# A change to a kernel

A Trainium2 kernel in raw Bass. Each change is traced through the code before it is run; then its result is given, and at the end why.

## The inputs

From the reference program:

~~~python
kernel_name = 'mk_recurrent_d1_jaxref_r8_c8ed87'
_drawn_inputs = setup_inputs
def setup_inputs(seed: int=0):
    np.random.seed(seed)
    _w = jnp.asarray
    def _L0_attn_setup():
        import jax, jax.numpy as jnp
        import numpy as np
        EMBED = 512
        H = 32
        KV = 8
        D = EMBED // H
        REP = H // KV
        def _rope(t, cos, sin):
            t = t.reshape(*t.shape[:-1], 2, D // 2)
            t1, t2 = (t[..., 0, :], t[..., 1, :])
            return jnp.concatenate([t1 * cos - t2 * sin, t1 * sin + t2 * cos], axis=-1)
        key = jax.random.key(seed)
        ks = jax.random.split(key, 7)
        B, S = (1, 256)
        x = jax.random.normal(ks[0], (B, S, EMBED), dtype=jnp.float32)
        wq = jax.random.normal(ks[1], (EMBED, EMBED), dtype=jnp.float32) * 0.02
        bq = jax.random.normal(ks[2], (EMBED,), dtype=jnp.float32) * 0.02
        wk = jax.random.normal(ks[3], (EMBED, KV * D), dtype=jnp.float32) * 0.02
        bk = jax.random.normal(ks[4], (KV * D,), dtype=jnp.float32) * 0.02
        wv = jax.random.normal(ks[5], (EMBED, KV * D), dtype=jnp.float32) * 0.02
        bv = jax.random.normal(ks[6], (KV * D,), dtype=jnp.float32) * 0.02
        return {'x': x, 'wq': wq, 'bq': bq, 'wk': wk, 'bk': bk, 'wv': wv, 'bv': bv}
    _L0_attn_in = _L0_attn_setup()
    def _L0_ffn_setup():
        import jax, jax.numpy as jnp
        import numpy as np
        C_CLAMP = 0.5
        EPS = 1e-06
        key = jax.random.key(seed)
        ks = jax.random.split(key, 6)
        B_, S, D, O, R, E = (4, 256, 512, 512, 16, 8)
        x = jax.random.normal(ks[0], (B_, S, D), dtype=jnp.float32)
        W = jax.random.normal(ks[1], (O, D), dtype=jnp.float32) * (1.0 / np.sqrt(D))
        b = jax.random.normal(ks[2], (O,), dtype=jnp.float32) * 0.01
        A = jax.random.normal(ks[3], (E, D, R), dtype=jnp.float32) * (1.0 / np.sqrt(D))
        Bm = jax.random.normal(ks[4], (E, R, O), dtype=jnp.float32) * (1.0 / np.sqrt(R))
        p_scores = jax.random.uniform(ks[5], (E,), dtype=jnp.float32)
        return {'x': x, 'W': W, 'b': b, 'A': A, 'B': Bm, 'p_scores': p_scores}
    _L0_ffn_in = _L0_ffn_setup()
    _d = {'L0_attn_x': _L0_attn_in['x'], 'L0_attn_wq': _L0_attn_in['wq'], 'L0_attn_bq': _L0_attn_in['bq'], 'L0_attn_wk': _L0_attn_in['wk'], 'L0_attn_bk': _L0_attn_in['bk'], 'L0_attn_wv': _L0_attn_in['wv'], 'L0_attn_bv': _L0_attn_in['bv'], 'L0_ffn_W': _L0_ffn_in['W'], 'L0_ffn_b': _L0_ffn_in['b'], 'L0_ffn_A': _L0_ffn_in['A'], 'L0_ffn_B': _L0_ffn_in['B'], 'L0_ffn_p_scores': _L0_ffn_in['p_scores']}
    _x0 = _d['L0_attn_x']
    _d['L0_attn_x'] = jax.random.normal(jax.random.fold_in(jax.random.key(seed), 1), (1, 1024, 512), dtype=_x0.dtype)
    del _x0
    return _d
def setup_inputs(seed=0):
    import zlib
    import numpy as np
    out = dict(_drawn_inputs(seed))
    spreads = {}
    factors = {'L0_attn_wq': 8.0,
     'L0_attn_bq': 8.0,
     'L0_attn_wk': 8.0,
     'L0_attn_bk': 8.0,
     'L0_attn_wv': 4.183,
     'L0_ffn_W': 2.852,
     'L0_ffn_b': 25.559,
     'L0_ffn_A': 5.79,
     'L0_ffn_B': 5.755,
     'L0_ffn_p_scores': 8.0,
     'L0_attn_bv': 4.493}
    for name, (base, spread) in spreads.items():
        noise = np.random.default_rng([zlib.crc32(name.encode()), seed]).standard_normal(out[name].shape)
        drawn = base * np.exp(spread * noise) if base else spread * noise
        out[name] = jnp.asarray(drawn.astype(out[name].dtype))
    for name, factor in factors.items():
        out[name] = (out[name] * factor).astype(out[name].dtype)
    return out
~~~

## The kernel

This version passes the check below. Parts that the changes do not touch are left out, as marked.

~~~python
from contextlib import ExitStack
import numpy as np
import concourse.bass as bass
from concourse import mybir
from concourse.alu_op_type import AluOpType as ALU
F32 = mybir.dt.float32
BF16 = mybir.dt.bfloat16
F32R = mybir.dt.float32r
ACT = mybir.ActivationFunctionType
AX = mybir.AxisListType
P = 128
S = 1024
E = 512
H, KV = 32, 8
D = E // H
REP = H // KV
NT = S // P
NE = E // P
HALF = S // 2
TH = NT // 2
CHUNKS = H // KV
RANK = 128
PARTS, PART_BUFS, FIRST = 2, 3, 3
Q_SLOTS = (0, 0, 1)
K_SLOTS = (0, 1, 0)
ROWS = 64
KR = D * len(Q_SLOTS)
KM = KR + 2
SLOT_DMAS = 2 * len(Q_SLOTS)
VC = 32
PB = 4
ROW_ORDER = [j // 2 + (D // 2) * (j % 2) for j in range(D)]
PARTNER = [i ^ 4 for i in range(32)]
C_CLAMP, EPS_LN, EPS_M = 0.5, 1e-5, 1e-6
PJ = ([("xT", t, "act") for t in range(4)]
      + [("k", 0, "dve"), ("xT", 4, "act"), ("xT", 5, "act"), ("q", (0, 0), "dve"), ("xT", 6, "act"), ("xT", 7, "act"),
         ("k", 1, "dve"), ("q", (0, 1), "dve")]
# ... lines 38 to 46 stand in the diff
        PJ += [("m", _i, "act")] + ([("m", _i + 1, "act")] if _i == 2 else [])
    PJ += [(_kind, _i, "act" if (_kind, _i) == ("u", 1) else "dve")]
    if (_kind, _i) == ("z", 0):
        PJ += [("max0", 0, "act")]
PJ_AT = {(kind, i): n for n, (kind, i, _) in enumerate(PJ)}
def emptied(n):
    who = PJ[n][2]
    return who, sum(w == who for _, _, w in PJ[:n + 1])
ST_PER, SM_PER = 66, 66
MAX1_AT, MAX0_AT = 9, 41
OUT1_AT, OUT0_AT = 18, 50
LOWEST = -3.0e38
BURST, LAG = 3, 2
BURSTS = -(-REP * NT // BURST)
BLOCKS = 2 + 3 * (NT - 2) // 2
CUTS = ((0, 0, 384), (0, 384, HALF), (1, 0, 256), (1, 256, HALF))
assert BLOCKS == BURSTS
def st_score(g, s, h):
    i = 4 * s + h
    return ST_PER * g + i + (i >= MAX1_AT) + (i >= MAX0_AT)
def st_max1(g):
    return ST_PER * g + MAX1_AT
def st_max0(g):
    return ST_PER * g + MAX0_AT + 1
def block_parts(b):
    if b in (0, BLOCKS - 1):
        return [(0 if b == 0 else NT - 1, 0, HALF)]
    two, third = (b - 1) // 3, (b - 1) % 3
    return [(1 + 2 * two + kt, a, z) for kt, a, z in ((CUTS[0],), CUTS[1:3], CUTS[3:])[third]]
def blocks_through(g, s):
    kt = s % NT
    return 2 * BLOCKS * g + BLOCKS * (s // NT) + (1 + (3 * kt + 1) // 2 if kt < NT - 1 else BLOCKS)
def sm_base(g):
    return 64 + SM_PER * g
def sm_score(g, j):
    return sm_base(g) + j + (1 if j >= OUT1_AT else 0) + (1 if j >= OUT0_AT else 0)
def sm_out1(g):
    return sm_base(g) + OUT1_AT
def sm_out0(g):
    return sm_base(g) + OUT0_AT + 1
LAST = KV - 1
PAIRED = (0, 2, 1, 3)
LAST_RING, LAST_MAX1 = 4, 8
BANK_C, BANK_Z, BANK_M = 2, (3, 0), 1
LAST_BANK_M = (4, "out1", 5, 6, "out0", 7, "tail")
SPLITS = {4: ((0, 1), (2,)), 5: ((3, 4), ()), 6: ((5, 6), (7, 8, 9))}
PIECE_U, PIECE_B = 2 * NE, 2 * NE + 1
PART_PAIRS = ((0, 0), (0, 1), (1, 0))
LATE_UNITS = {0: [(4, 0), (4, 1), (4, 2)], 1: [(4, 3), (4, NE), (5, 0)], 2: [(5, 1), (5, 2), (5, 3)],
              3: [(5, NE), (6, 0), (6, 1)], 4: [(6, 2), (6, 3), (6, NE)], 5: [(7, 0), (7, 1), (7, 2)],
              6: [(7, 3), (7, NE)]}
def last_score(s, k):
    i = 4 * s + k
    return i + (i >= LAST_MAX1)
def last_values(s):
    return 2 * BLOCKS * LAST + (s // 2 + 1 if s < 2 * NT - 2 else s - NT + 2)
def build(nc, x, wq, wk, wv, biases, bv, wT, b, A, B, p_sc, cosT, sinT, ident, identb, ones, out):
    ctx = ExitStack()
    with ctx:
        def sb(name, shape, dt=F32):
            return ctx.enter_context(nc.sbuf_tensor(name, shape, dt))
        def sem(name):
            return ctx.enter_context(nc.semaphore(name))
        with nc.sbuf_tensor("x_high_parts", [P, 2 * NE * HALF], F32R) as x_high_parts:
            pass
        x_sb = sb("x_sb", [P, NT, E])
        n_parts = PART_BUFS * PARTS * HALF
        wq_at = 2 * S + 4 * HALF
        with nc.sbuf_tensor("in_front_of_wq", [P, wq_at], F32):
            with nc.sbuf_tensor("wq_high", [P, NE, E], F32R) as wq_high:
                pass
        arena = sb("arena", [P, n_parts + 2 * HALF * 2 + NE * E + 2 * S])
        probs = arena[:, 0:PB * REP * HALF].rearrange("p (b h n) -> p b h n", b=PB, h=REP)
        def piece(start, *shape):
            letters = "abcd"[:len(shape)]
            return arena[:, start:start + int(np.prod(shape))].rearrange(
                f"p ({' '.join(letters)}) -> p {' '.join(letters)}", **dict(zip(letters, shape)))
# ... lines 124 to 270 left out
        halves = [(kind, i) for kind, i, _ in PJ if kind in "kq"]
# ... lines 272 to 294 left out
        def _(sp):
# ... lines 296 to 318 left out
            def low_rows():
                for n in (0, *range(2, len(halves))):
# ... lines 321 to 332 left out
            first_rows(halves.index(("q", (0, 0))), 0)
            for n, (kind, i) in enumerate(halves):
# ... lines 335 to 338 left out
                if n == len(halves) - 2:
# ... lines 340 to 400 left out
        def _(pool):
# ... lines 402 to 438 left out
                pool.wait_ge(sin_mul, n + 1)
                pool.tensor_tensor(rotated_at(n), rotated_at(n), swp[:, n % 2, :], ALU.add).then_inc(rotated, 1)
            def low_part(n):
                pool.wait_ge(part1, n + 1)
                pool.tensor_tensor(part(n, 1), rotated_at(n), part(n, 0).bitcast(F32),
                                   ALU.subtract).then_inc(part2, 1)
            def low_of_tokens(hh):
                pool.wait_ge(x_high_done, hh + 1)
                for c in range(NE):
                    pool.tensor_tensor(x_low[:, hh, c, :], xT[:, hh, c, :], x_high[:, hh, c, :].bitcast(F32),
                                       ALU.subtract).then_inc((x_low0_done, x_low1_done)[hh], 1)
            def maxima(half, count, filled, emptied_by):
                if count <= 2:
                    pool.wait_ge(sm_free, filled)
                else:
                    pool.wait_ge(max_both, filled)
                if emptied_by is not None:
                    pool.wait_ge(*emptied_by)
                pool.tensor_tensor(maxp[:, half, 0:16], row_top[:, half, :], consts[:, 3:4].broadcast_to((P, 16)),
                                   ALU.add).then_inc(max_hi, 1)
                pool.wait_ge(max_hi, count)
                pool.tensor_tensor(maxp[:, half, 16:32], row_top[:, half, :], maxp[:, half, 0:16],
                                   ALU.subtract).then_inc(max_parts, 1)
            rope_sum(0)
            for n in range(len(halves) - 2):
                low_part(n)
                if (halves[n]) == ("k", 1):
                    pool.tensor_tensor(difference, rotated_at(0), rotated_at(n), ALU.subtract).then_inc(diff_done, 1)
                if halves[n] == ("q", (0, 1)):
                    pool.wait_ge(pj_full, PJ_AT["rows of d", 0] + 1)
                    pool.wait_ge(wq_put, 2 * CHUNKS)
                    low_columns(2)
                    low_columns(3)
                    pool.wait_ge(a_high_done, 1)
                    pool.tensor_tensor(a_low[:, :, :], A_sb[:, :, :], a_high.bitcast(F32),
                                       ALU.subtract).then_inc(a_low_done, 1)
                    pool.wait_ge(pj_full, PJ_AT["q", (1, 0)] + 1)
                    low_of_tokens(0)
                if halves[n] == ("q", (1, 0)):
                    pool.wait_ge(pj_full, PJ_AT["q", (1, 1)] + 1)
                    low_of_tokens(1)
                if halves[n] == ("q", (1, 1)):
                    for k, c in enumerate((0, 1)):
                        pool.wait_ge(wT_high_done, 3 + k)
                        pool.tensor_tensor(by_columns(wT_low_parts[:, c, :]), by_columns(wT_sb[:, c, :]),
                                           wT_high(c).bitcast(F32), ALU.subtract).then_inc(wT_low_pool, 1)
                    pool.wait_ge(b_high_done, 1)
                    pool.tensor_tensor(b_low[:, :], B_sb[:, :], b_high[:, :].bitcast(F32),
                                       ALU.subtract).then_inc(b_low_done, 1)
                if halves[n] == ("q", (2, 0)):
                    maxima(0, 1, 32, None)
                if n < len(halves) - 3:
                    rope_sum(n + 1)
                if (halves[n]) == ("k", 1):
                    pool.wait_ge(diff_hi, 1)
                    pool.tensor_tensor(difference_part(1), difference, difference_part(0).bitcast(F32),
                                       ALU.subtract).then_inc(diff_lo, 1)
            def split(n):
                rope_sum(n)
                low_part(n)
            def gamma(t):
                pool.wait_ge(norm_done, 2 * t + (3 if t == 2 else 2))
                pool.tensor_tensor(gam[:, t, :], norms[:, t, :], consts[:, 1:2].broadcast_to((P, 2)),
                                   ALU.pow).then_inc(pow_step, 1)
                pool.wait_ge(pow_step, 4 * t + 1)
                pool.tensor_scalar(gam[:, t, 1:2], gam[:, t, 1:2], EPS_M, None, ALU.add).then_inc(pow_step, 1)
                pool.wait_ge(pow_step, 4 * t + 2)
                pool.tensor_tensor(gam[:, t, 1:2], gam[:, t, 1:2], consts[:, 2:3], ALU.pow).then_inc(pow_step, 1)
                pool.wait_ge(pow_step, 4 * t + 3)
                pool.tensor_tensor(gam[:, t, 0:1], gam[:, t, 0:1], gam[:, t, 1:2], ALU.mult).then_inc(pow_step, 1)
                pool.wait_ge(pow_step, 4 * t + 4)
                pool.tensor_scalar(gam[:, t, 0:1], gam[:, t, 0:1], C_CLAMP, 1.0, ALU.mult,
                                   ALU.min).then_inc(gamma_done, 1)
            def group_values(g):
                cols = slice(g * D, (g + 1) * D)
                if g >= 2:
                    pool.wait_ge(pv_done, 2 * BLOCKS * (g - 1))
                pool.tensor_tensor(vg[:, g % 2, :, 0:D], v_sb[:, :, cols],
# ... lines 517 to 524 stand in the diff
            maxima(1, 2, 64, None)
            def first_sum(t):
                pool.wait_ge(gamma_done, t + 1)
                pool.wait_ge(pj_act, emptied(PJ_AT["m", t])[1])
                pool.tensor_scalar(m_sb[:, t % 3, :], m_sb[:, t % 3, :], gam[:, t, 0:1], None,
                                   ALU.mult).then_inc(m_scaled, 1)
                pool.wait_ge(m_scaled, {2: 1, 3: 3}[t])
                pool.tensor_tensor(z_sb[:, t, :], z_sb[:, t, :], m_sb[:, t % 3, :], ALU.add).then_inc(gate_in, 1)
            def first_gate(t):
                pool.wait_ge(gate_tanh, t + 1)
                pool.tensor_scalar(m_sb[:, t % 3, :], m_sb[:, t % 3, :], 1.0, None, ALU.add).then_inc(m_scaled, 1)
                pool.wait_ge(m_scaled, {1: 2, 2: 4, 3: 5}[t])
                pool.tensor_tensor(z_sb[:, t, :], z_sb[:, t, :], m_sb[:, t % 3, :], ALU.mult).then_inc(gate_done, 1)
            gamma(2)
            first_sum(2)
            first_gate(1)
            gamma(3)
            first_sum(3)
            first_gate(2)
            def scale_turned(n, to):
                came = turned.rearrange("p (t h c) -> p t h c", t=TH, h=REP)
                sums = rsum[:, :].rearrange("p (t h) -> p t h", t=TH)
                pool.wait_ge(turned_out, n + 1)
                pool.tensor_tensor(sums, came[:, :, :, D], consts[:, 2:3].unsqueeze(2).broadcast_to((P, TH, REP)),
                                   ALU.pow).then_inc(sums_inv, 1)
                pool.wait_ge(sums_inv, n + 1)
                pool.tensor_tensor(to.rearrange("p t (h d) -> p t h d", h=REP), came[:, :, :, 0:D],
                                   sums.unsqueeze(3).broadcast_to((P, TH, REP, D)), ALU.mult).then_inc(heads_scaled, 1)
            def finish(g, half, n, gate_at):
                pool.wait_ge(heads_scaled, 2 * g + half + 1)
                cols = bass.ds(g * (REP * D), REP * D)
                ts = slice(half * TH, (half + 1) * TH)
                pool.tensor_tensor(gated[:, :, :], scaled[:, :, :], gate_at[:, :, cols],
                                   ALU.mult).then_inc(heads_gated, 1)
                pool.wait_ge(heads_gated, n + 1)
                pool.tensor_tensor(x_sb[:, ts, cols], x_sb[:, ts, cols], gated[:, :, :],
                                   ALU.add).then_inc(group_done, 1)
            def split_late(n):
                if n < NE:
                    pool.tensor_copy(late_part(n, 0), x_high[:, 1, n, :]).then_inc(late_high, 1)
                    pool.tensor_copy(late_part(n, 1), x_low[:, 1, n, :]).then_inc(late_low, 1)
                    return
                if n == NE:
                    pool.wait_ge(ffn_in, 80)
                pool.tensor_copy(late_part(n, 0), late_piece(n)).then_inc(late_high, 1)
                pool.wait_ge(late_high, n + 1)
                pool.tensor_tensor(late_part(n, 1), late_piece(n), late_part(n, 0).bitcast(F32),
                                   ALU.subtract).then_inc(late_low, 1)
            def step(g, first=False):
                early, later = SPLITS.get(g, ((), ()))
                if not first:
                    group_values(g)
                    if early:
                        pool.wait_ge(pv_done, 2 * BLOCKS * g)
                    for n in early:
                        split_late(n)
                    scale_turned(2 * g - 1, late_heads[:, :, (g - 1) * (REP * D):g * (REP * D)])
                maxima(0, 2 * g + 3, 2 * g + 1,
                       (pj_full, PJ_AT["max0", 0] + 1) if first else (st_full, st_max0(g - 1) + 1))
                if first:
                    first_gate(3)
                for n in later:
                    split_late(n)
                scale_turned(2 * g, scaled[:, :, :])
                if first:
                    pool.wait_ge(gate_done, TH)
                    for t in range(TH):
                        pool.wait_ge(x_in[t], 32)
                finish(g, 0, g, z_sb)
                maxima(1, 2 * g + 4, 2 * g + 2, (st_full, st_max1(g) + 1))
            step(0, first=True)
            for g in range(1, LAST):
                step(g)
            def add_late(t):
                pool.wait_ge(gate_done, t + 1)
                pool.wait_ge(x_in[t], 32)
                held = late_heads[:, t - TH, 0:LATE]
                pool.tensor_tensor(held, held, late_gate[:, t - TH, 0:LATE], ALU.mult).then_inc(late_scaled, 1)
# ... lines 603 to 615 left out
        def _(act):
# ... lines 617 to 625 left out
                    hh = t // (NT - 1)
                    act.wait_ge(pj_act, (hh + 1) * TH)
                    act.wait_ge(xn_done, (hh + 1) * TH)
                    act.activation(x_high[:, hh], xT[:, hh], ACT.Copy).then_inc(x_high_done, 1)
            def cast(n):
                act.wait_ge(rotated, n + 1)
                if n == FIRST + PART_BUFS:
                    act.wait_ge(first_put[1], 48)
                if n >= FIRST + PART_BUFS:
                    act.wait_ge(stacked[n - PART_BUFS], 16 * SLOT_DMAS)
                act.activation(part(n, 0), rotated_at(n), ACT.Copy).then_inc(part1, 1)
            def put_k(what, i):
                e = PJ_AT[what, i]
                act.wait_ge(pj_full, e + 1)
                rows = slice(i * ROWS, i * ROWS + KR)
                act.activation(k_first[rows, :], pj(e)[rows, :], ACT.Copy).then_inc(pj_act, 1)
            def put_q():
                for h in range(REP):
                    e = PJ_AT["rows of q", h]
                    act.wait_ge(pj_full, e + 1)
                    act.activation(qA[0:ROWS + KR, 0, 0, h, :], pj(e)[0:ROWS + KR, :], ACT.Copy).then_inc(pj_act, 1)
            def keep_u(hh):
                e = PJ_AT["u", hh]
                act.wait_ge(a_in, 32)
                act.wait_ge(pj_full, e + 1)
                act.activation(u_high_part[:, :] if hh == 0 else uT[:, HALF:S], pj(e), ACT.Copy,
                               scale=p_sb[:, 0:1]).then_inc(u_high_done if hh == 0 else pj_act, 1)
            def first_relu(e):
                act.wait_ge(sm_full, 2 * e + 1)
                if e >= 2:
                    act.wait_ge(sm_free, 2 * (e - 1))
                act.activation(relus[:, e % 2, :], sm[:, 2 * e % 4, :], ACT.Relu).then_inc(relu_done, 1)
            def gate_tanh_of(t):
                act.wait_ge(gate_in, t + 1)
                act.activation(m_sb[:, t % 3, :], dense(t), ACT.Tanh, scale=0.5).then_inc(gate_tanh, 1)
            def square_of_m(t, norms_in):
                n = PJ_AT["m", t]
                act.wait_ge(pj_full, n + 1)
                if t == 2:
                    act.wait_ge(pj_full, PJ_AT["m", TH - 1] + 1)
                if t >= 3:
                    act.wait_ge(gate_done, t - 2)
                if t >= 1:
                    act.wait_ge(norm_done, norms_in)
                act.activation(junk[:, 1, :], pj(n), ACT.Square,
                               accum_out=norms[:, t, 1:2]).then_inc(norm_done, 1)
                act.activation(m_sb[:, t % 3, :], pj(n), ACT.Copy).then_inc(pj_act, 1)
            def square_of_z(t):
                if t == TH - 1:
                    act.wait_ge(dense3_free, 1)
                    act.wait_ge(norm_done, 2 * t + 1)
                else:
                    act.wait_ge(pj_dve, emptied(PJ_AT["z", t])[1])
                act.activation(junk[:, 0, :], z_sb[:, t, :], ACT.Square,
                               accum_out=norms[:, t, 0:1]).then_inc(norm_done, 1)
            def squares(t):
                square_of_m(t, 2 * t)
                square_of_z(t)
            for n in range(3):
                cast(n)
            put_q()
            act.wait_ge(diff_done, 1)
            act.activation(difference_part(0), difference, ACT.Copy).then_inc(diff_hi, 1)
            cast(3)
            put_k("rows of k", 1)
            put_k("rows of d", 0)
            def high_of_wT(c):
                act.wait_ge(ffn_in, 48)
                act.wait_ge(wq_low_done, 4)
                act.wait_ge(pj_full, PJ_AT["q", (1, 1)] + 1)
                act.activation(wT_high(c), by_columns(wT_sb[:, c, :]), ACT.Copy).then_inc(wT_high_done, 1)
            entry, waiting = 0, None
            for kind, i, rows in MIXED:
                if kind == "v":
                    cast(waiting)
                    waiting = None
                if (kind, i) == ("z", 2):
# ... lines 703 to 709 stand in the diff
                        high_of_wT(WT_HIGH[kind, i, r])
                    if (kind, i, r) == B_HIGH:
                        act.activation(b_high[:, :], B_sb[:, :], ACT.Copy).then_inc(b_high_done, 1)
                    first_relu(entry)
                    entry += 1
                    if (kind, i, r) == ("q", (1, 0), 1):
# ... lines 716 to 726 stand in the diff
                    keep_u(i)
                if kind == "z" and i != 2:
                    squares(i)
                if (kind, i) == ("z", 0):
                    act.wait_ge(pj_full, PJ_AT["max0", 0] + 1)
                    act.activation(maxT[:, 0, :], pj(PJ_AT["max0", 0]).bitcast(BF16)[0:32, 0:P],
                                   ACT.Copy).then_inc(pj_act, 1)
            def evacuate(blocks, half, free):
                act.wait_ge(pv_done, blocks)
                if free is not None:
                    act.wait_ge(*free)
                act.activation(heads[half], oT[:, :], ACT.Copy).then_inc(heads_out, 1)
            def copy_turned(n, at):
                act.wait_ge(sm_full, at + 1)
                act.wait_ge(heads_scaled, n)
                act.activation(turned, sm[:, at % 4, :], ACT.Copy).then_inc(turned_out, 1)
            def step(g, first=False):
                for s in range(16):
                    for h in range(REP):
                        if 4 * s + h == OUT1_AT and not first:
                            copy_turned(2 * g - 1, sm_out1(g))
                        if 4 * s + h == OUT0_AT:
                            copy_turned(2 * g, sm_out0(g))
                        if 4 * s + h == MAX1_AT:
                            act.wait_ge(st_full, st_max1(g) + 1)
                            if not first:
                                act.wait_ge(max_in, 16 * 2 * g)
                            act.activation(maxT[:, 1, :], st[:, st_max1(0) % 3, :].bitcast(BF16)[0:32, 0:P],
                                           ACT.Copy).then_inc(st_free, 1)
                        if 4 * s + h == MAX0_AT:
                            act.wait_ge(st_full, st_max0(g) + 1)
                            act.wait_ge(max_in, 16 * (2 * g + 1))
                            act.activation(maxT[:, 0, :], st[:, st_max0(0) % 3, :].bitcast(BF16)[0:32, 0:P],
                                           ACT.Copy).then_inc(st_free, 1)
                        act.wait_ge(st_full, st_score(g, s, h) + 1)
                        if h == 0 and not (first and s < PB):
                            act.wait_ge(pv_done, blocks_through(g, s - PB) if s >= PB
                                        else blocks_through(g - 1, s - PB + 16))
                        if first and h == 0 and s == 0:
                            act.wait_ge(sin_mul, len(halves))
                        if first and h == 0 and s == 1:
                            act.wait_ge(part2, len(halves))
                        if first and h == 0 and s == 2:
                            act.wait_ge(dense3_full, 1)
                        if first and h == 0 and s == 3:
                            act.wait_ge(stacked[len(halves) - 1], 16 * SLOT_DMAS)
                        act.activation(probs[:, s % PB, h, :], st[:, st_score(0, s, h) % 3, :], ACT.Exp,
                                       scale=float(D) ** -0.5).then_inc(st_free, 1)
                        if first and (s, h) == (0, 2):
                            square_of_z(2)
                        if first and (s, h) == (2, 1):
                            square_of_z(3)
                        if first and (s, h) in ((1, 1), (5, 3), (8, 3)):
                            gate_tanh_of({1: 1, 5: 2, 8: 3}[s])
                        if (s, h) == (1, 1) and not first:
                            evacuate(blocks_through(g - 1, 2 * NT - 1), 1, (sm_full, sm_out1(g - 1) + 1))
                        if (s, h) == (9, 1):
                            evacuate(blocks_through(g, NT - 1), 0, None if first else (sm_full, sm_out0(g - 1) + 1))
            step(0, first=True)
            for g in range(1, LAST):
                step(g)
            for s in range(2 * NT):
                if 4 * s == LAST_MAX1:
                    act.wait_ge(last_full, LAST_MAX1 + 1)
                    act.wait_ge(max_in, 16 * 2 * LAST)
                    act.activation(maxT[:, 1, :], last_bank(LAST_MAX1).bitcast(BF16)[0:32, 0:P],
                                   ACT.Copy).then_inc(last_free, 1)
                act.wait_ge(pv_done, last_values(s - PB) if s >= PB else blocks_through(LAST - 1, s - PB + 2 * NT))
                for k, h in enumerate(PAIRED):
                    act.wait_ge(last_full, last_score(s, k) + 1)
                    act.activation(probs[:, s % PB, h, :], last_bank(last_score(s, k)), ACT.Exp,
                                   scale=float(D) ** -0.5).then_inc(last_free, 1)
                if s == 1:
                    evacuate(2 * BLOCKS * LAST, 1, (sm_full, sm_out1(LAST - 1) + 1))
                if s == NT + 1:
                    evacuate(last_values(NT - 1), 0, (sm_full, sm_out0(LAST - 1) + 1))
                if s in (7, 10, 13):
                    gate_tanh_of({7: 4, 10: 5, 13: 6}[s])
            gate_tanh_of(7)
            evacuate(last_values(2 * NT - 1), 1, (m_full, LAST_BANK_M.index("out1") + 1))
        @block.vector
        def _(dve):
            def normalise(t):
                dve.wait_ge(rstd_done, t + 1)
                if t >= 2:
                    dve.wait_ge(pj_full, PJ_AT["xT", t - 2] + 1)
                dve.tensor_scalar(xn[:, t % 2, :], x_sb[:, t, :], mv[:, t, 0:1], rstd[:, t:t + 1],
                                  ALU.subtract, ALU.mult).then_inc(xn_done, 1)
            dve.memset(zeros, 0.0).then_inc(zeros_set, 1)
            for t in range(NT):
                dve.wait_ge(x_in[t], 16)
                dve.bn_stats(stats[:, t, :], x_sb[:, t, :]).then_inc(stats_done, 1)
                dve.wait_ge(stats_done, t + 1)
                dve.bn_aggr(mv[:, t, :], stats[:, t, :]).then_inc(mean_var, 1)
                if t >= 1:
                    normalise(t - 1)
            normalise(NT - 1)
            def rope(kind, i):
                n = halves.index((kind, i))
                col = CHUNKS if kind == "k" else i[0]
                hh = i if kind == "k" else i[1]
                e = PJ_AT[kind, i]
                tok = slice(hh * HALF, (hh + 1) * HALF)
                dve.wait_ge(pj_full, e + 1)
                if n >= 2:
                    dve.wait_ge(part2, n - 1)
                if n == 4:
                    dve.wait_ge(diff_done, 1)
                dve.scalar_tensor_tensor(rotated_at(n), pj(e), bias[:, col, 0:1], cos_sb[:, tok],
                                         ALU.add, ALU.mult).then_inc(cos_mul, 1)
                dve.stream_shuffle(swp[:, n % 2, :], pj(e), PARTNER).then_inc(pj_dve, 1)
                dve.wait_ge(pj_dve, emptied(e)[1])
                dve.scalar_tensor_tensor(swp[:, n % 2, :], swp[:, n % 2, :], bias[:, col, 1:2], sin_sb[:, tok],
                                         ALU.add, ALU.mult).then_inc(sin_mul, 1)
            dve.wait_ge(small_in, 64)
            dve.wait_ge(tab_in, 64)
            for kind, i in halves[:4]:
                rope(kind, i)
            def keep_values(hh):
                e = PJ_AT["v", hh]
                dve.wait_ge(pj_full, e + 1)
                dve.tensor_copy(v_sb[:, hh * TH:(hh + 1) * TH, :],
                                pj(e).rearrange("p (t n) -> p t n", t=TH)).then_inc(pj_dve, 1)
            keep_values(0)
            def top_of_sum(to, bank, n):
                dve.wait_ge(relu_done, n + 1)
                return dve.tensor_tensor_reduce(relus[:, n % 2, :], bank, relus[:, n % 2, :], 1.0, LOWEST,
                                                ALU.add, ALU.max, to)
            def first_row_max(e):
                dve.wait_ge(sm_full, 2 * e + 2)
                top_of_sum(row_top[:, e // 16, e % 16:e % 16 + 1], sm[:, (2 * e + 1) % 4, :], e).then_inc(sm_free, 2)
            def row_max(g, j, count):
                n, e = sm_score(g, j), j // 2
                dve.wait_ge(sm_full, n + 1)
                dve.tensor_reduce(half_top[:, e // 16, e % 16, j % 2:j % 2 + 1], sm[:, n % 4, :], AX.X,
                                  ALU.max).then_inc(sm_free, count)
            def both_halves(g, half):
                dve.wait_ge(sm_free, sm_score(g, 32 * half + 31) + 1)
                dve.wait_ge(max_parts, 2 * g + half + 1)
                dve.tensor_tensor(row_top[:, half, :], half_top[:, half, :, 0], half_top[:, half, :, 1],
                                  ALU.max).then_inc(max_both, 1)
            def gate_sum(t):
                dve.wait_ge(gamma_done, t + 1)
                if t < TH:
                    dve.wait_ge(pj_act, emptied(PJ_AT["m", t])[1])
                dve.scalar_tensor_tensor(dense(t), m_sb[:, t % 3, :], gam[:, t, 0:1], dense(t),
                                         ALU.mult, ALU.add).then_inc(gate_in, 1)
            def gate(t):
# ... lines 875 to 881 stand in the diff
                                  wT_high(c).bitcast(F32), ALU.subtract).then_inc(wT_low_dve, 1)
            def low_of_u():
                dve.wait_ge(u_high_done, 1)
                dve.scalar_tensor_tensor(u_low, pj(PJ_AT["u", 0]), p_sb[:, 0:1], u_high_part[:, :].bitcast(F32),
                                         ALU.mult, ALU.subtract).then_inc(pj_dve, 1)
            def add_b(t):
                e = PJ_AT["z", t]
                dve.wait_ge(pj_full, e + 1)
                dve.tensor_tensor(z_sb[:, t, :], pj(e), b_sb[:, :], ALU.add).then_inc(pj_dve, 1)
            n = 0
            for kind, i, rows in MIXED:
# ... lines 893 to 900 stand in the diff
                        low_of_wT(WT_LOW[kind, i, r] - 2, WT_LOW[kind, i, r])
                    if (kind, i, r) in gate_work:
                        stage, t = gate_work[kind, i, r]
                        stage(t)
                if kind == "q":
                    rope("q", i)
                if (kind, i) == ("u", 0):
# ... lines 908 to 915 stand in the diff
                dve.wait_ge(m_full, use + 1)
                dve.wait_ge(heads_scaled, n)
                if done is not None:
                    dve.wait_ge(group_done, done)
                dve.reciprocal(rsum[:, :].rearrange("p (t h) -> p t h", t=TH), bank[:, :, :, D]).then_inc(sums_inv, 1)
                dve.wait_ge(sums_inv, n + 1)
                dve.tensor_tensor(to.rearrange("p t (h d) -> p t h d", h=REP), bank[:, :, :, 0:D],
                                  rsum[:, :].rearrange("p (t h) -> p t h", t=TH).unsqueeze(3)
                                  .broadcast_to((P, TH, REP, D)), ALU.mult).then_inc(heads_scaled, 1)
                dve.wait_ge(heads_scaled, n + 1)
                dve.sem_inc(m_free, 1)
            def group(g, first=False):
                for j in range(64):
                    if j == 1 and not first:
                        both_halves(g - 1, 1)
                    if j == 33:
                        both_halves(g, 0)
                    row_max(g, j, 2 if j in (OUT1_AT - 1, OUT0_AT - 1) else 1)
                    if first and j == 5:
                        dve.wait_ge(dense3_full, 1)
                        dve.tensor_tensor(z_sb[:, TH - 1, :], oT[:, :], b_sb[:, :], ALU.add).then_inc(dense3_free, 1)
            group(0, first=True)
            for g in range(1, LAST):
                group(g)
            both_halves(LAST - 1, 1)
            def late_dense(t):
                unread = uT[:, 0:HALF]
                use = LAST_BANK_M.index(t)
                dve.wait_ge(z_full, t - TH + 1)
                dve.tensor_tensor(dense(t), sm[:, BANK_Z[t % 2], :], b_sb[:, :], ALU.add).then_inc(z_free, 1)
                dve.wait_ge(gate_done, t - 2)
                dve.wait_ge(m_full, use + 1)
                dve.tensor_copy(m_sb[:, t % 3, :], sm[:, BANK_M, :]).then_inc(m_free, 1)
                dve.wait_ge(z_free, t - TH + 1)
                dve.wait_ge(m_free, use + 1)
                for k, values in ((1, m_sb[:, t % 3, :]), (0, dense(t))):
                    dve.wait_ge(norm_done, 2 * t + 1 - k)
                    dve.scalar_tensor_tensor(unread, values, 1.0, values, ALU.mult, ALU.mult,
                                             accum_out=norms[:, t, k:k + 1]).then_inc(norm_done, 1)
            late_dense(4)
            scale_heads("out1", 2 * LAST - 1, late_heads[:, :, LATE - REP * D:LATE], None)
            gate_sum(4)
            late_dense(5)
            gate(4)
            gate_sum(5)
            late_dense(6)
            gate(5)
            gate_sum(6)
            scale_heads("out0", 2 * LAST, scaled[:, :, :], LAST)
            late_dense(7)
            gate(6)
            gate_sum(7)
            gate(7)
            scale_heads("tail", 2 * LAST + 1, scaled[:, :, :], LAST + 1)
            dve.tensor_tensor(scaled[:, :, :], scaled[:, :, :], late_gate[:, :, LATE:E], ALU.mult).then_inc(last_gated, 1)
            dve.wait_ge(last_gated, 1)
            for t in range(TH, NT):
                dve.wait_ge(x_in[t], 32)
            dve.tensor_tensor(x_sb[:, TH:NT, LATE:E], x_sb[:, TH:NT, LATE:E], scaled[:, :, :],
                              ALU.add).then_inc(group_done, 1)
        @block.tensor
        def _(pe):
            def claim(n):
                if n >= 4:
                    who, count = emptied(n - 4)
                    pe.wait_ge(pj_act if who == "act" else pj_dve, count)
            def project(kind, i, weight, columns, moving, rows=0):
                n = PJ_AT[kind, i]
                claim(n)
                for c in range(NE):
                    mm = pe.matmul(pj(n), weight[:, c, columns], moving[:, c, :], start=(c == 0), stop=(c == NE - 1))
                    if c == NE - 1:
                        mm.then_inc(pj_full, 1)
                    if c % 2 == 1:
                        for _ in range(max(0, min(2, rows - (c - 1)))):
                            next_maximum()
            def project_parts(kind, i, stationary, moving, rows):
                n = PJ_AT[kind, i]
# ... lines 994 to 1042 left out
            def put_rows(kind, i):
# ... lines 1044 to 1047 left out
                for which in range(PARTS):
# ... lines 1049 to 1051 left out
                    else:
                        of = halves.index(("k", i) if kind == "rows of k" else ("q", (0, 0)))
# ... lines 1054 to 1069 left out
            for kind, i, _ in PJ[:PJ_AT["q", (1, 0)]]:
# ... lines 1071 to 1077 left out
                elif kind == "k":
# ... lines 1079 to 1081 left out
                elif kind == "q":
                    pe.wait_ge(wq_put, 2)
                    project("q", i, wq_sb, slice(0, P), xT[:, i[1]])
                elif kind == "v":
# ... lines 1086 to 1099 left out
            def next_maximum():
# ... lines 1101 to 1107 left out
                elif e == 16:
# ... lines 1109 to 1169 left out
            for n in (0, *range(2, len(halves) - 2)):
# ... lines 1171 to 1193 left out
            def group(g, first=False):
                rows = slice(ROWS * (g % 2), ROWS * (g % 2) + KM)
                for i in range(64):
# ... lines 1197 to 1224 left out
                    elif half == 1:
                        values(g, 0, burst - LAG + BLOCKS)
                    elif first:
# ... lines 1228 to 1247 left out
            def claim_last(n):
                if n >= LAST_RING:
                    pe.wait_ge(last_free, n - LAST_RING + 1)
                elif n == 3:
# ... lines 1252 to 1274 left out
            def late_unit(t, c):
                if c < NE:
                    if c == 0 and t < TH + 2:
                        pe.wait_ge(sm_free, sm_score(LAST - 1, 62) + 1)
                    elif c == 0:
# ... lines 1280 to 1293 left out
            def last_group():
                pe.wait_ge(low_in, 48)
                pe.wait_ge(late_low, 2 * NE + 2)
                for u in range(NT):
# ... lines 1298 to 1313 left out
                    elif u < NT - 1:
# ... lines 1315 to 1321 left out
            for n in range(len(halves) - 2, len(halves)):
# ... lines 1323 to 1370 left out
~~~

## The check

Each version is built for the chip and then run in the instruction-level simulator with its race detector on. The run must end, and the outputs must be finite and agree with the reference within bounds. A version can fail by a data race, a semaphore race, a deadlock, NaN or inf, wrong values, a read of memory that it has not written, or a refusal by the build. The simulator fills memory that was never written with NaN and refuses most reads of bytes that still belong to an earlier tile.

## Change 1, to the kernel above

~~~diff
--- before.py
+++ after.py
@@ -38,9 +38,10 @@
       + [("rows of q", h, "act") for h in range(REP)]
       + [("v", 0, "dve"), ("rows of k", 1, "act"), ("rows of d", 0, "act")])
 MIXED = [("q", (1, 0), 4), ("v", 1, 0), ("q", (1, 1), 4), ("u", 0, 3), ("q", (2, 0), 3), ("u", 1, 3), ("q", (2, 1), 3),
-         ("z", 0, 3), ("q", (3, 0), 2), ("z", 1, 2), ("q", (3, 1), 2), ("z", 2, 3)]
+         ("z", 0, 3), ("q", (3, 0), 2), ("q", (3, 1), 2), ("z", 1, 2), ("z", 2, 3)]
 WT_HIGH = {("u", 0, 0): 2, ("u", 0, 1): 3, ("q", (2, 0), 0): 0, ("q", (2, 0), 1): 1}
 B_HIGH = ("u", 0, 2)
+CAST_LATER = (("u", 0), ("z", 2))
 WT_LOW = {("u", 0, 2): 2, ("u", 1, 1): 3}
 for _kind, _i, _rows in MIXED:
     if _kind == "z":
@@ -517,8 +518,8 @@
                                    bv_sb[:, cols].unsqueeze(1).broadcast_to((P, NT, D)), ALU.add).then_inc(v_ready, 1)
             gamma(0)
             split(len(halves) - 2)
+            split(len(halves) - 1)
             gamma(1)
-            split(len(halves) - 1)
             pool.wait_ge(pj_dve, emptied(PJ_AT["v", 1])[1])
             pool.wait_ge(bv_in, 16)
             group_values(0)
@@ -703,7 +704,7 @@
                     square_of_m(2, 4)
                     square_of_m(3, 5)
                 for r in range(rows):
-                    if r == 2 and waiting is not None:
+                    if r == 2 and waiting is not None and (kind, i) not in CAST_LATER:
                         cast(waiting)
                         waiting = None
                     if (kind, i, r) in WT_HIGH:
@@ -716,11 +717,13 @@
                         act.wait_ge(a_in, 32)
                         act.wait_ge(pj_full, PJ_AT["xT", NT - 1] + 1)
                         act.activation(a_high, A_sb[:, :, :], ACT.Copy).then_inc(a_high_done, 1)
-                    if (kind, i, r) == ("z", 1, 1):
+                    if (kind, i, r) == ("q", (3, 1), 1):
                         gate_tanh_of(0)
                 if kind == "q":
+                    if waiting is not None:
+                        cast(waiting)
                     waiting = halves.index((kind, i))
-                elif waiting is not None:
+                elif waiting is not None and (kind, i) != CAST_LATER[0]:
                     cast(waiting)
                     waiting = None
                 if kind == "u":
@@ -875,7 +878,7 @@
                 dve.wait_ge(gate_tanh, t + 1)
                 dve.scalar_tensor_tensor(dense(t), m_sb[:, t % 3, :], 1.0, dense(t),
                                          ALU.add, ALU.mult).then_inc(gate_done, 1)
-            gate_work = {("z", 1, 0): (gate_sum, 0), ("q", (3, 1), 0): (gate, 0), ("z", 2, 0): (gate_sum, 1)}
+            gate_work = {("q", (3, 1), 0): (gate_sum, 0), ("z", 1, 0): (gate, 0)}
             def low_of_wT(k, c):
                 dve.wait_ge(wT_high_done, k + 1)
                 dve.tensor_tensor(by_columns(wT_low_parts[:, c, :]), by_columns(wT_sb[:, c, :]),
@@ -893,8 +896,6 @@
                 if (kind, i) == ("z", 0):
                     dve.wait_ge(ffn_in, 48)
                 for r in range(rows):
-                    if (kind, i, r) == ("z", 2, 2):
-                        add_b(2)
                     first_row_max(n)
                     n += 1
                     if (kind, i, r) in WT_LOW:
@@ -908,8 +909,9 @@
                     low_of_u()
                 if kind == "v":
                     keep_values(i)
-                if kind == "z" and i != 2:
+                if kind == "z":
                     add_b(i)
+            gate_sum(1)
             def scale_heads(what, n, to, done):
                 use = LAST_BANK_M.index(what)
                 bank = sm[:, BANK_M, :].rearrange("p (t h c) -> p t h c", t=TH, h=REP)
~~~

### Trace

1. The hunks, in order.
 - MIXED swaps `("z", 1, 2)` and `("q", (3, 1), 2)`. This reorders PJ, its bank ring and the `emptied` counts. CAST_LATER is new.
 - Pool: `split(9)` moves ahead of `gamma(1)` (rotated, part2, pow_step, gamma_done).
 - ACT: the cast at `r == 2` is skipped for u0 and z2.
 - ACT: `gate_tanh_of(0)` moves to q(3,1) r1. A q entry casts a waiting half first, and u0 no longer casts at its end.
 - DVE: `gate_sum(0)` goes to q(3,1) r0 and `gate(0)` to z1 r0. `gate_sum(1)` leaves z2 r0.
 - DVE: `add_b(2)` leaves z2 r2.
 - DVE: `add_b(2)` comes after the z2 rows, followed by `gate_sum(1)` (gate_in, pj_dve).

2. PJ tail. The old order is q21, m0, z0, max0, q30, m1, z1, q31, m2, m3, z2. The new one is q21, m0, z0, max0, q30, q31, m1, z1, m2, m3, z2. `claim(n)` waits on n-4, so call the ring positions A to D. New: q21 A, m0 B, z0 C, max0 D, q30 A, q31 B, m1 C, z1 D, m2 A, m3 B, z2 C. m1 waits for z0 (`add_b(0)`), z1 for the max0 copy, m2 and m3 for the shuffles of q30 and q31, and z2 for the ACT copy of m1. `emptied` is computed from PJ. Each engine must empty in PJ order. DVE does z0, q30, q31, z1, z2; ACT does m0, max0, m1, m2, m3. Both match. The last occupant of D changes from q31 to z1, and the PE lines that take that bank for group 0 are left out.

3. Casts. The halves are k0, q00, k1, q01, q10..q31 = 0..9. `cast(4)` comes at v1. After q11, waiting = 5; u0 skips it at both places; q20 at r2 casts 5. u1 at r2 casts 6 and z0 at r2 casts 7. q30 sets 8; q31's end casts 8 and sets 9; z1's end casts 9. At z2 nothing waits. part1 therefore still rises in the order 0..9, and every half is cast once.

4. Does the late `cast(5)` block anything? It needs rotated 6. Pool gives that in `rope_sum(5)`, after `low_of_tokens(1)`, which needs x_high and q11 only. Pool's `low_part(5)` then waits for part1 6. wT_high counts 3 and 4 come at q20 r0 and r1, now ahead of the cast. DVE `rope(6)` asks part2 >= 5, which is `low_part(4)`, and `rope(7)` asks 6. No cycle.

5. Tail of Pool against ACT. `gamma(0)` needs norm_done 2, from `squares(0)` after z0. `split(8)` needs sin_mul 9 and part1 9 (`cast(8)` at q31's end). `split(9)` needs sin_mul 10 and part1 10 (`cast(9)` at z1's end, before `squares(1)`). `gamma(1)` then needs norm_done 4. `cast(8)` waits for `stacked[5]` and `cast(9)` for `stacked[6]`, whose halves are complete earlier. The SP lines are left out, but nothing printed makes a cycle.

6. Gate of t = 0. DVE at q31 r0 waits for gamma_done 1, then gate_in = 1. ACT at q31 r1 waits for gate_in 1 and writes `m_sb[:, 0]`. DVE at z1 r0 waits for gate_tanh 1 and makes gate_done 1. `square_of_m(3, 5)` waits for gate_done 1 before it reuses slot 3 % 3 = 0. norm_done runs 2, 4, then 5 and 6 for m2 and m3, and 7 for `square_of_z(2)`. The row maxima use their own relus, and `n` still steps once per row. Closed.

7. Who increments gate_in? For t = 0 to 3, DVE does in `gate_sum(0)` and `gate_sum(1)`; Pool does in `first_sum(2)` and `first_sum(3)`. ACT's `gate_tanh_of(1)` waits for gate_in >= 2. Is Pool's increment still behind DVE's second one? In the passing code `gate_sum(1)` stood at z2 r0 and `add_b(2)` at r2. The chain was: add_b(2), pj_dve, `square_of_z(2)` waiting on `emptied(PJ_AT["z", 2])`, norm_done 7, `gamma(2)`, gamma_done 3, `first_sum(2)`. Hence `gate_sum(1)` was behind that pj_dve increment.

8. Now `add_b(2)` comes first and `gate_sum(1)` after it. The same chain carries only `add_b(2)` to Pool. Other links: `maxima(1, 2, 64, None)` needs sm_free 64, from the first 32 row maxima, all ahead of `add_b(2)`. `first_sum(2)` also waits for pj_act m2 and its own m_scaled. ACT reaches `square_of_z(2)` after score (0, 2), so st_full 3. In a ring of four sm banks, maxima j = 0..3 ask at most sm_free 64, so no `row_max(0, ·)`, which would sit behind `gate_sum(1)`, is needed by then. The exact PE loop is left out. On the printed lines Pool's increment and DVE's second are unordered.

9. Can the early Pool increment mislead the wait? gate_in could read 2 from `gate_sum(0)` plus `first_sum(2)`. `gate_tanh_of(1)` follows exp (1, 1), score 5. If PE issues maximum j = 4 before that score, sm_free 65 is needed, and that is `row_max(0, 0)`, after `gate_sum(1)`. The data are then probably safe: `dense(1)` would be finished. The semaphore nevertheless has two unordered increments, either of which can bring the value to 2. `gate_sum(1)` itself waits for gamma_done 2, which Pool gives before `gamma(2)`, so in practice it likely runs first, but nothing holds Pool until it has. The Trainium skill (the architecture overview) says that engines run in parallel and synchronise only through semaphores.

10. Other shared semaphores. gate_done: `gate(0)` by DVE, then Pool's `first_gate(1)` behind gate_tanh 2; ordered. norm_done is ACT only here. gate_in for t = 3: `first_sum(3)` needs norm_done 8, hence dense3_free, which DVE gives at j = 5, after `gate_sum(1)`. So only `first_sum(2)` is exposed. Of Pool's `first_sum` and `first_gate` calls only `first_gate(1)`, behind gate_tanh 2, touches `m_sb[:, 1]` and `z_sb[:, 1]`.

11. Weighing. No cycle and no wrong value appears on the printed lines. The foremost fault is the lost order between DVE's `gate_sum(1)` and Pool's `first_sum(2)` on gate_in, met by the wait for 2. It is a semaphore race on the printed lines, softened by the later order through PE that may cover the wait. The forecast is a semaphore race, with a real chance of a pass.

Verdict before the run: it fails with a semaphore race (chance of passing: 38 in 100).

### Result

The version passed the check.

## Why change 1 passed

A near version deadlocked:

~~~text
DeadlockException: Deadlock detected!
simulate(): machine quiescent with 47 timeline(s) still parked — deadlock:
  core 0 I-167: parked on SemWait { wait: SyncWait { sync_type: semaphore, id: 173, ant_name: Some("sm_full"), wait_mode: sem_ge_imm, wait_value: Some(64), wait_reg: None }, receive_overhead_ns: 0 }
  core 0 I-2474: parked on SemWait { wait: SyncWait { sync_type: semaphore, id: 173, ant_name: Some("sm_full"), wait_mode: sem_ge_imm, wait_value: Some(60), wait_reg: None }, receive_overhead_ns: 11 }
[cut]
~~~

From that version to this one:

~~~diff
--- before.py
+++ after.py
@@ -519,6 +519,6 @@
             gamma(0)
             split(len(halves) - 2)
+            split(len(halves) - 1)
             gamma(1)
-            split(len(halves) - 1)
             pool.wait_ge(pj_dve, emptied(PJ_AT["v", 1])[1])
             pool.wait_ge(bv_in, 16)
~~~

The tightest place is Pool's tail after the swap in `MIXED`. Half 9, `("q", (3, 1))`, is now `waiting` when z1 is reached. z1 has two rows, so `r == 2` never comes, and ACT runs `cast(9)` at the end of z1, just ahead of `squares(1)`. `cast(9)` waits for `rotated` 10, which `rope_sum(9)` inside `split(len(halves) - 1)` gives. `gamma(1)` waits for `norm_done` 4, which `squares(1)` gives.

With `split(len(halves) - 1)` ahead of `gamma(1)`, Pool gives `rotated` 10 first and the chain ends. The near version had `gamma(1)` first: Pool waited for `norm_done` 4, ACT for `rotated` 10, a closed cycle. The printed part of the message shows only results of it. A wait for `sm_full` 60 is 2·29+2, so likely DVE's `first_row_max(29)`, the first row of z2. Likely PE was held there because z2 reuses m1's bank and ACT empties m1 only in `squares(1)`. The instruction waiting for 64 is not named.

The kernel before the change ran `gamma(1)` first safely, because q(3,1) followed z1 and its cast came at z2, after `squares(1)`. The rule, that opposite orders of two mutual dependences on two in-order queues deadlock, comes from the code.

On a chip. No chip run of this version is shown, and a pass in the simulator leaves that open.

The trace in hindsight. Step 11 went wrong. It called the `gate_in` order "a semaphore race on the printed lines", although step 9 had found what likely keeps the data safe. ACT reaches `gate_tanh_of(1)` only after exp (1, 1), score 5. If PE issues maximum 4 before that score, it first needs `sm_free` 65, which `row_max(0, 0)` gives after `gate_sum(1)` on DVE. The wait for 2 then starts with DVE's increment already made, so Pool's cannot stand in for it. Without that, if the wait does not count Pool's increment, that increment must be ordered after the wait or after the increments counted. The PE loop is left out, so the first stays likely and the second is not shown; the detector reported nothing.

Step 11 assumed that two unordered increments are a fault in themselves, without settling whether one that the wait did not count could stand in for one that it counted. Step 5 had all the facts of the real risk, `cast(9)` "before `squares(1)`" and `split(9)` before `gamma(1)`, but closed with "nothing printed makes a cycle" and never said that the swapped Pool lines are what prevents one. The passing version has the `gate_in` pattern of step 8, and it passed. The last sentence of step 7 also has the order turned round: in the old code `gate_sum(1)` at z2 r0 stood ahead of the `pj_dve` increment of `add_b(2)` at r2, not behind it, and that is what put Pool's increment after DVE's second one.

To carry over. When a reordering moves a cast ahead of other work on one engine, check that the engine feeding that cast does not first wait for that other work. For a semaphore with two incrementing engines, ask whether each increment that its wait does not count can stand in for one that it counts.
